# Two-stage layer-norm prologue spread into the main loop, and a new row-to-partition layout for adj, x and out

A Trainium2 kernel in raw Bass, reviewed for correctness before it was run.

## The reference

~~~python
import numpy as np
import jax
import jax.numpy as jnp
def _softmax(x, axis=-1):
    return jax.nn.softmax(x, axis=axis)
def _gelu(x):
    return jax.nn.gelu(x, approximate=True)
def _silu(x):
    return jax.nn.silu(x)
def _sigmoid(x):
    return jax.nn.sigmoid(x)
def _layernorm(x, axis=-1, eps=1e-5):
    m = jnp.mean(x, axis=axis, keepdims=True)
    v = jnp.var(x, axis=axis, keepdims=True)
    return (x - m) / jnp.sqrt(v + eps)
def _scatter_add(tgt, idx, src, axis=0):
    return tgt.at[idx].add(src)
def _segment_sum(src, seg, n):
    return jax.ops.segment_sum(src, seg, n)
kernel_name = 'mk_adj_preln_d1_adj_64_278616'
def setup_inputs(seed: int = 0):
    np.random.seed(seed)
    _w = jnp.asarray
    def _rec_inputs():
        import jax
        import jax.numpy as jnp
        _gk = jax.random.key(seed)
        x = -9.806e-05 + 1 * jax.random.normal(jax.random.fold_in(_gk, 1), (4096, 64), jnp.float32)
        _a = jax.random.bernoulli(jax.random.fold_in(_gk, 2), 0.000976562, (4096, 4096))
        _af = _a.astype(jnp.float32)
        adj = _af
        return x, adj
    x, adj = _rec_inputs()
    def _L0_gnn_setup():
        import jax, jax.numpy as jnp
        import numpy as np
        N, D_IN, D_OUT = (8192, 64, 64)
        MAX_NEIGH = 100
        DECAY = 0.5
        key = jax.random.key(seed)
        k1, k2, k3, k4 = jax.random.split(key, 4)
        stdv = 1.0 / np.sqrt(D_OUT)
        inputs = {'input': jax.random.normal(k1, (N, D_IN), dtype=jnp.float32), 'adj': jax.random.randint(k2, (N, N), 0, 2).astype(jnp.float32), 'weight': jax.random.uniform(k3, (D_IN, D_OUT), minval=-stdv, maxval=stdv, dtype=jnp.float32), 'bias': jax.random.uniform(k4, (D_OUT,), minval=-stdv, maxval=stdv, dtype=jnp.float32)}
        return inputs
    _L0_gnn_all = _L0_gnn_setup()
    _L0_gnn_in = {k: v for k, v in _L0_gnn_all.items() if k in ('weight', 'bias', )}
    del _L0_gnn_all
    return {
        "x": x,
        "adj": adj,
        "L0_gnn_weight": _L0_gnn_in["weight"],
        "L0_gnn_bias": _L0_gnn_in["bias"],
    }
def reference(x, adj, L0_gnn_weight, L0_gnn_bias):
    import jax
    import jax.numpy as jnp
    def _L0_gnn_ref(input, adj, weight, bias):
        import jax, jax.numpy as jnp
        import numpy as np
        N, D_IN, D_OUT = (8192, 64, 64)
        MAX_NEIGH = 100
        DECAY = 0.5
        support = input @ weight
        mask = (adj != 0).astype(support.dtype)
        rank = jnp.cumsum(mask, axis=1)
        deg = rank[:, -1:]
        k = jnp.minimum(deg, float(MAX_NEIGH))
        pos = rank - (deg - k)
        w = mask * jnp.where(pos > 0, DECAY ** (k - pos), 0.0)
        out = w @ support + bias
        return out
    h = jnp.maximum(_layernorm(x, axis=-1), 0.0)
    x = x + _L0_gnn_ref(h, adj, L0_gnn_weight, L0_gnn_bias)
    return x
_drawn_inputs = setup_inputs
def setup_inputs(seed=0):
    import zlib
    import numpy as np
    out = dict(_drawn_inputs(seed))
    spreads = {}
    factors = {}
    for name, (base, spread) in spreads.items():
        noise = np.random.default_rng([zlib.crc32(name.encode()), seed]).standard_normal(out[name].shape)
        drawn = base * np.exp(spread * noise) if base else spread * noise
        out[name] = jnp.asarray(drawn.astype(out[name].dtype))
    for name, factor in factors.items():
        out[name] = (out[name] * factor).astype(out[name].dtype)
    return out
~~~

## The kernel before

This version passed the check below.

~~~python
from contextlib import ExitStack
import concourse.bass as bass
from concourse import mybir
from concourse.alu_op_type import AluOpType as ALU
P = 128
MAX_NEIGH = 100
EPS = 1e-5
PARTS = 3
def decayed_neighbour_layer(nc, x, adj, weight, bias, out):
    F32, BF16, I16 = mybir.dt.float32, mybir.dt.bfloat16, mybir.dt.int16
    ACT = mybir.ActivationFunctionType
    X = mybir.AxisListType.X
    N, D = x.shape
    TILES = 8
    GROUPS = 2
    GT = TILES // GROUPS
    GR = GT * P
    ROWS = TILES * P
    SUPERS = N // ROWS
    BC = P - 1
    BLOCKS = N // BC
    TAIL = N - BLOCKS * BC
    CB = 2
    BUFS = 4
    CHUNKS = BLOCKS // CB
    CW = TAIL + CB * BC
    LB = BUFS * CB
    LOOPS = BLOCKS // LB
    ALL = BLOCKS + 1
    STEPS = GROUPS * ALL
    W3 = PARTS * D
    ONE = 1 << 7
    FULL = MAX_NEIGH * ONE
    SHIFT = 127 - MAX_NEIGH
    XT = N // P
    SETS = [(b, LB) for b in range(ALL - LB, 0, -LB)] + [(0, 1)]
    PIECES = [slice(ALL - LB, ALL), slice(0, ALL - LB)]
    POOL_SETS = (2, 3)
    assert TAIL == 32 and BLOCKS % LB == 0
    ctx = ExitStack()
    with ctx:
        def sb(name, shape, dt):
            return ctx.enter_context(nc.sbuf_tensor(name, shape, dt))
        def sem(name):
            return ctx.enter_context(nc.semaphore(name))
        adj_sb = sb("adj_sb", [P, BUFS, TILES, CW], F32)
        mask_t = sb("mask_t", [P, 2, ROWS], BF16)
        mask_tail = sb("mask_tail", [P, ROWS], BF16)
        wts = sb("wts", [P, 2, ROWS], BF16)
        wts_tail = sb("wts_tail", [P, ROWS], BF16)
        sp = sb("sp", [P, ALL, W3], BF16)
        xs = sb("xs", [P, ALL, D], F32)
        xb = sb("xb", [P, XT * D], F32)
        xc = sb("xc", [P, ALL, D], F32)
        sq = sb("sq", [P, ALL, D], F32)
        h_t = sb("h_t", [P, 2, LB // 2, P], F32)
        sup = sb("sup", [P, ALL, D], F32)
        acc_sb = sb("acc_sb", [P, TILES, PARTS, D], F32)
        out_sb = sb("out_sb", [P, XT * D], F32)
        stat = sb("stat", [P, 8, ALL], F32)
        bias_sb = sb("bias_sb", [P, D], F32)
        w2 = sb("w2", [P, P], F32)
        ident = sb("ident", [P, P], F32)
        ident_h = sb("ident_h", [P, P], BF16)
        cnt_w = sb("cnt_w", [P, P], BF16)
        cnt_tail = sb("cnt_tail", [P, P], BF16)
        tr_ps = [ctx.enter_context(nc.psum_tensor(f"tr_ps{g}", [P, 1024], BF16)) for g in range(GROUPS)]
        cnt_ps = ctx.enter_context(nc.psum_tensor("cnt_ps", [P, GROUPS, 512], F32))
        acc_ps = ctx.enter_context(nc.psum_tensor("acc_ps", [P, TILES // 2, 512], F32))
        x_zeroed = sem("x_zeroed")
        rows_zeroed = sem("rows_zeroed")
        mask_tail_zeroed = sem("mask_tail_zeroed")
        warm = sem("warm")
        x_landed = [sem("x_landed0"), sem("x_landed1")]
        x_tail_landed = sem("x_tail_landed")
        small_landed = sem("small_landed")
        adj_landed = [sem(f"adj_landed{i}") for i in range(BUFS)]
        out_landed = sem("out_landed")
        last_out_landed = sem("last_out_landed")
        const_step = sem("const_step")
        ident_ready = sem("ident_ready")
        const_ready = sem("const_ready")
        w_zeroed = sem("w_zeroed")
        w_landed = sem("w_landed")
        mean_step = sem("mean_step")
        centred = [sem(f"centred{e}") for e in range(len(SETS))]
        squared = sem("squared")
        summed = sem("summed")
        norm_step = [sem("norm_step0"), sem("norm_step1")]
        root_ready = sem("root_ready")
        xc_transposed = sem("xc_transposed")
        ht_ready = sem("ht_ready")
        sup_product = sem("sup_product")
        sup_ready = sem("sup_ready")
        split_step = [sem("split_step0"), sem("split_step1")]
        first_parts_ready = sem("first_parts_ready")
        more_parts_ready = sem("more_parts_ready")
        tr_done = sem("tr_done")
        first_masks_ready = sem("first_masks_ready")
        carry_ready = sem("carry_ready")
        counted = sem("counted")
        wts_ready = sem("wts_ready")
        product_done = [sem("product_done0"), sem("product_done1")]
        acc_read = [sem("acc_read0"), sem("acc_read1")]
        xb_ready = sem("xb_ready")
        pool_sum = sem("pool_sum")
        last_sum = sem("last_sum")
        block = ctx.enter_context(nc.Block())
        def of_set(e):
            return slice(SETS[e][0], sum(SETS[e]))
        def centre(eng, e):
            eng.wait_ge(mean_step, 2 * e + 2)
            if eng is not nc.vector:
                eng.wait_ge(x_landed[1], 32)
                eng.wait_ge(rows_zeroed, 1)
            eng.tensor_tensor(xc[:, of_set(e)], xs[:, of_set(e)], per_row(stat[:, 1, of_set(e)], D), ALU.subtract
                              ).then_inc(centred[e], 1)
        def split(eng, who, e, k):
            step = split_step[who]
            blk = of_set(e)
            eng.wait_ge(norm_step[who], 6)
            eng.wait_ge(sup_ready, e + 1)
            eng.tensor_tensor(sup[:, blk], sup[:, blk], per_row(stat[:, 7, blk], D), ALU.mult).then_inc(step, 1)
            eng.wait_ge(step, 4 * k + 1)
            eng.tensor_copy(sp[:, blk, 0:D], sup[:, blk]).then_inc(step, 1)
            eng.wait_ge(step, 4 * k + 2)
            eng.tensor_tensor(sup[:, blk], sup[:, blk], sp[:, blk, 0:D], ALU.subtract).then_inc(step, 1)
            eng.wait_ge(step, 4 * k + 3)
            eng.tensor_copy(sp[:, blk, D:2 * D], sup[:, blk]).then_inc(step, 1)
            eng.wait_ge(step, 4 * k + 4)
            return eng.tensor_tensor(sp[:, blk, 2 * D:W3], sup[:, blk], sp[:, blk, D:2 * D], ALU.subtract)
        @block.sync
        def _(sp_):
            by_block = x[TAIL:N, :].rearrange("(b p) d -> p b d", p=BC)
            for i, blocks in enumerate((slice(BLOCKS - LB, BLOCKS), slice(0, BLOCKS - LB))):
                for p0, p1 in ((0, 112), (112, BC)):
                    sp_.dma_start(xs[1 + p0:1 + p1, 1 + blocks.start:1 + blocks.stop], by_block[p0:p1, blocks]
                                  ).then_inc(x_landed[i], 16)
            sp_.wait_ge(x_zeroed, 2)
            sp_.dma_start(xs[0:TAIL, 0], x[0:TAIL, :]).then_inc(x_tail_landed, 16)
            with sp_.Fori(0, SUPERS) as s:
                row0 = sp_.snap(s * ROWS)
                for c in range(CHUNKS):
                    if c == BUFS - 1:
                        free = STEPS
                    else:
                        free = (STEPS if c >= BUFS else 0) + GROUPS * CB * ((c - BUFS) % CHUNKS + 1)
                    sp_.wait_ge(tr_done, s * STEPS + free)
                    sp_.nop(nofuse=True)
                    hi = N - c * CB * BC
                    lo = 0 if c == CHUNKS - 1 else hi - CB * BC - 1
                    rows = adj[bass.ds(row0, ROWS), lo:hi]
                    sp_.dma_start(adj_sb[:, c % BUFS, :, CW - (hi - lo):CW], rows.rearrange("(t p) c -> p t c", p=P)
                                  ).then_inc(adj_landed[c % BUFS], 16)
            sp_.wait_ge(adj_landed[0], 16 * SUPERS * CHUNKS // BUFS)
            sp_.sem_inc(adj_landed[0], 16)
            for g in range(GROUPS):
                t0 = (SUPERS - 1) * TILES + g * GT
                sp_.wait_ge(last_sum, PARTS * (g + 1))
                sp_.dma_start(out[t0 * P:(t0 + GT) * P, :].rearrange("(t p) d -> p t d", p=P),
                              out_sb[:, t0 * D:(t0 + GT) * D].rearrange("p (t d) -> p t d", d=D)
                              ).then_inc(last_out_landed, 16)
            sp_.wait_ge(last_out_landed, 16 * GROUPS)
        @block.gpsimd
        def _(pool):
            pool.sem_inc(pool_sum, 1)
            pool.memset(w2[:], 0.0).then_inc(w_zeroed, 1)
            pool.memset(xs[0:1, 1:ALL - LB], 0.0).then_inc(rows_zeroed, 1)
            steps = [0]
            def const(instruction):
                instruction.then_inc(const_step, 1)
                steps[0] += 1
                pool.wait_ge(const_step, steps[0])
            def diagonal(tile, op, fill, base=0):
                n = tile.shape[1]
                const(pool.affine_select(out=tile, in_=tile, compare_op=op, fill=fill, base=base,
                                         pattern=[[-1, n]], channel_multiplier=1))
            const(pool.memset(ident[:], 0.0))
            diagonal(ident[:], ALU.not_equal, 1.0)
            pool.sem_inc(ident_ready, 1)
            const(pool.memset(ident_h[:], 0.0))
            diagonal(ident_h[:], ALU.not_equal, 1.0)
            const(pool.memset(cnt_w[:], -float(ONE)))
            diagonal(cnt_w[:], ALU.is_gt, 0.0)
            diagonal(cnt_w[:], ALU.not_equal, float(FULL))
            const(pool.memset(cnt_w[0:1, :], -1.0))
            const(pool.memset(cnt_w[:, 0:1], float(ONE)))
            const(pool.memset(cnt_w[0:1, 0:1], 1.0))
            const(pool.memset(cnt_tail[:], -float(ONE)))
            diagonal(cnt_tail[:], ALU.is_gt, 0.0)
            diagonal(cnt_tail[:], ALU.not_equal, float(FULL))
            const(pool.memset(cnt_tail[TAIL:TAIL + 1, :], -1.0))
            const(pool.memset(cnt_tail[:, TAIL:P], 0.0))
            pool.sem_inc(const_ready, 1)
            for e in POOL_SETS:
                centre(pool, e)
            pool.dma_start(bias_sb[:], bias.rearrange("(a d) -> a d", a=1).broadcast_to([P, D])).then_inc(small_landed, 16)
            pool.dma_start(xb[:].rearrange("p (t d) -> p t d", d=D), x.rearrange("(t p) d -> p t d", p=P)
                           ).then_inc(small_landed, 16)
            for e in range(1, len(SETS)):
                split(pool, 1, e, e - 1).then_inc(more_parts_ready, 1)
            pool.wait_ge(small_landed, 32)
            x3 = xb[:].rearrange("p (t d) -> p t d", d=D)
            pool.tensor_tensor(x3, x3, bias_sb[:].unsqueeze(1).broadcast_to([P, XT, D]), ALU.add).then_inc(xb_ready, 1)
            pool.wait_ge(xb_ready, 1)
            with pool.Fori(0, SUPERS - 1) as s:
                row0, col0 = pool.snap(s * ROWS), pool.snap(s * (TILES * D))
                pool.wait_ge(acc_read[0], s + 1)
                pool.wait_ge(acc_read[1], s + 1)
                pool.nop(nofuse=True)
                rows = out_sb[:, bass.ds(col0, TILES * D)].rearrange("p (t d) -> p t d", d=D)
                for k in range(PARTS):
                    other = xb[:, bass.ds(col0, TILES * D)].rearrange("p (t d) -> p t d", d=D) if k == 0 else rows
                    if k:
                        pool.wait_ge(pool_sum, s * PARTS + k + 1)
                        pool.nop(nofuse=True)
                    pool.tensor_tensor(rows, acc_sb[:, :, k], other, ALU.add).then_inc(pool_sum, 1)
                pool.wait_ge(pool_sum, s * PARTS + PARTS + 1)
                pool.nop(nofuse=True)
                pool.dma_start(out[bass.ds(row0, ROWS), :].rearrange("(t p) d -> p t d", p=P), rows
                               ).then_inc(out_landed, 16)
            pool.wait_ge(out_landed, 16 * (SUPERS - 1))
        @block.scalar
        def _(act):
            act.wait_ge(w_zeroed, 1)
            for i in range(2):
                act.dma_start(w2[i * D:(i + 1) * D, i * D:(i + 1) * D], weight).then_inc(w_landed, 16)
            act.wait_ge(warm, 1)
            act.activation(stat[:, 3, 0:1], stat[:, 3, 0:1], ACT.Sqrt).then_inc(warm, 1)
            def square(e):
                act.wait_ge(centred[e], 1)
                act.activation(sq[:, of_set(e)], xc[:, of_set(e)], ACT.Square).then_inc(squared, 1)
            def root(i):
                act.wait_ge(norm_step[i], 1)
                act.wait_ge(warm, 2)
                act.activation(stat[:, 3, PIECES[i]], stat[:, 2, PIECES[i]], ACT.Sqrt).then_inc(root_ready, 1)
            def bring(e):
                b0, nb = SETS[e]
                act.wait_ge(sup_product, e + 1)
                act.copy(sup[:, b0:b0 + nb], acc_ps[:, e % 4, 0:nb * D].rearrange("p (b d) -> p b d", d=D)
                         ).then_inc(sup_ready, 1)
            square(0)
            for e, (b, n) in enumerate(SETS):
                pairs, parts = (n + 1) // 2, P if n > 1 else D
                act.wait_ge(xc_transposed, e + 1)
                act.activation(h_t[0:parts, e % 2, 0:pairs],
                               cnt_ps[0:parts, e % 2, 0:pairs * P].rearrange("p (t r) -> p t r", r=P),
                               ACT.Relu).then_inc(ht_ready, 1)
                if e == 0:
                    root(0)
                else:
                    square(e)
                    bring(e - 1)
            bring(len(SETS) - 1)
            root(1)
            def encode(base, n, dst):
                for g in range(GROUPS):
                    act.wait_ge(counted, base + (n * GROUPS + g + 1))
                    cols = slice(g * GR, (g + 1) * GR)
                    act.activation(dst[:, cols].bitcast(I16), cnt_ps[0:dst.shape[0], g], ACT.Relu
                                   ).then_inc(wts_ready, 1)
            def rest_of_row(base):
                with act.Fori(1, LOOPS) as q:
                    for t in range(LB):
                        encode(base + q * (LB * GROUPS), t, wts[:, t % 2])
                encode(base, BLOCKS, wts_tail[:])
            for t in range(LB):
                encode(0, t, wts[:, t % 2])
            with act.Fori(0, SUPERS - 1) as s:
                base = s * STEPS
                rest_of_row(base)
                for t in range(LB):
                    encode(base + STEPS, t, wts[:, t % 2])
                    if t == 0:
                        act.wait_ge(product_done[1], s + 1)
                        act.wait_ge(pool_sum, s * PARTS + 1)
                        act.copy(acc_sb[:, GT:TILES].rearrange("p (a t) k d -> p a (t k d)", a=2),
                                 acc_ps[:, 2:4, 0:2 * W3]).then_inc(acc_read[1], 1)
            rest_of_row((SUPERS - 1) * STEPS)
        @block.vector
        def _(dve):
            def group(tile, g):
                return tile[:, g * GR:(g + 1) * GR]
            def masks(base, n, t, g):
                dve.wait_ge(tr_done, base + (STEPS + n * GROUPS + g + 1))
                dst, rows = (mask_tail, TAIL) if t is None else (mask_t[:, t % 2], P)
                return dve.tensor_scalar(dst[0:rows, g * GR:(g + 1) * GR], tr_ps[g][0:rows, 0:GR], 0.0, None,
                                         ALU.not_equal)
            def carry(base, n, t, g, tail=False):
                dve.wait_ge(wts_ready, base + (n * GROUPS + g + 1))
                dst = mask_tail[TAIL:TAIL + 1] if tail else mask_t[0:1, (t + 1) % 2]
                dve.tensor_scalar(dst[:, g * GR:(g + 1) * GR], wts[0:1, t % 2, g * GR:(g + 1) * GR].bitcast(I16),
                                  float(FULL), None, ALU.min).then_inc(carry_ready, 1)
            def no_carry(g):
                dve.memset(mask_t[0:1, 0, g * GR:(g + 1) * GR], 0.0).then_inc(carry_ready, 1)
            def mean(e):
                at = of_set(e)
                if e == 0:
                    dve.wait_ge(x_landed[0], 32)
                    dve.wait_ge(x_zeroed, 1)
                elif SETS[e][0] > 0:
                    dve.wait_ge(x_landed[1], 32)
                    dve.wait_ge(rows_zeroed, 1)
                else:
                    dve.wait_ge(x_tail_landed, 16)
                    dve.wait_ge(x_zeroed, 2)
                dve.tensor_reduce(stat[:, 0, at], xs[:, at], X, ALU.add).then_inc(mean_step, 1)
                dve.wait_ge(mean_step, 2 * e + 1)
                dve.tensor_scalar(stat[:, 1, at], stat[:, 0, at], 1.0 / D, None, ALU.mult).then_inc(mean_step, 1)
            def sum_squares(e):
                dve.wait_ge(squared, e + 1)
                dve.tensor_reduce(stat[:, 6, of_set(e)], sq[:, of_set(e)], X, ALU.add).then_inc(summed, 1)
            def variance(i):
                at = PIECES[i]
                dve.wait_ge(summed, len(SETS) if i else 1)
                dve.tensor_scalar(stat[:, 2, at], stat[:, 6, at], 1.0 / D, EPS, ALU.mult, ALU.add
                                  ).then_inc(norm_step[i], 1)
            def scale(i):
                at, step = PIECES[i], norm_step[i]
                dve.wait_ge(root_ready, i + 1)
                dve.reciprocal(stat[:, 4, at], stat[:, 3, at]).then_inc(step, 1)
                dve.wait_ge(step, 2)
                dve.tensor_tensor(stat[:, 5, at], stat[:, 4, at], stat[:, 4, at], ALU.mult).then_inc(step, 1)
                dve.wait_ge(step, 3)
                dve.tensor_tensor(stat[:, 6, at], stat[:, 5, at], stat[:, 2, at], ALU.mult).then_inc(step, 1)
                dve.wait_ge(step, 4)
                dve.tensor_scalar(stat[:, 5, at], stat[:, 6, at], -0.5 * 2 ** SHIFT, 1.5 * 2 ** SHIFT, ALU.mult, ALU.add
                                  ).then_inc(step, 1)
                dve.wait_ge(step, 5)
                dve.tensor_tensor(stat[:, 7, at], stat[:, 5, at], stat[:, 4, at], ALU.mult).then_inc(step, 1)
            dve.memset(xs[0:1, ALL - LB:ALL], 0.0).then_inc(x_zeroed, 1)
            dve.memset(xs[:, 0], 0.0).then_inc(x_zeroed, 1)
            dve.memset(stat[:, 3, 0:1], 1.0).then_inc(warm, 1)
            dve.memset(mask_tail[:], 0.0).then_inc(mask_tail_zeroed, 1)
            mean(0)
            centre(dve, 0)
            sum_squares(0)
            variance(0)
            mean(1)
            centre(dve, 1)
            scale(0)
            mean(2)
            mean(3)
            mean(4)
            centre(dve, 4)
            split(dve, 0, 0, 0).then_inc(first_parts_ready, 1)
            for e in range(1, len(SETS)):
                sum_squares(e)
            variance(1)
            for t in range(2):
                for g in range(GROUPS):
                    masks(0, t, t, g).then_inc(first_masks_ready, 1)
            for g in range(GROUPS):
                dve.wait_ge(first_masks_ready, 2 * GROUPS)
                no_carry(g)
            scale(1)
            dve.wait_ge(mask_tail_zeroed, 1)
            def rest_of_row(base):
                with dve.Fori(1, LOOPS - 1) as q:
                    inner = base + q * (LB * GROUPS)
                    for t in range(LB):
                        for g in range(GROUPS):
                            masks(inner, t + 2, t, g)
                            carry(inner, t, t, g)
                for t in range(LB):
                    n = BLOCKS - LB + t
                    for g in range(GROUPS):
                        if t < LB - 2:
                            masks(base, n + 2, t, g)
                        elif t == LB - 2:
                            masks(base, BLOCKS, None, g)
                        else:
                            masks(base, ALL, 0, g)
                        carry(base, n, t, g, tail=t == LB - 1)
                for g in range(GROUPS):
                    masks(base, ALL + 1, 1, g)
                    no_carry(g)
            for t in range(LB):
                for g in range(GROUPS):
                    masks(0, t + 2, t, g)
                    carry(0, t, t, g)
            with dve.Fori(0, SUPERS - 1) as s:
                base = s * STEPS
                rest_of_row(base)
                for t in range(LB):
                    for g in range(GROUPS):
                        masks(base + STEPS, t + 2, t, g)
                        carry(base + STEPS, t, t, g)
                    if t == 0:
                        dve.wait_ge(product_done[0], s + 1)
                        dve.wait_ge(pool_sum, s * PARTS + 1)
                        dve.tensor_copy(acc_sb[:, 0:GT].rearrange("p (a t) k d -> p a (t k d)", a=2),
                                        acc_ps[:, 0:2, 0:2 * W3]).then_inc(acc_read[0], 1)
            rest_of_row((SUPERS - 1) * STEPS)
            dve.wait_ge(xb_ready, 1)
            for g in range(GROUPS):
                dve.wait_ge(product_done[g], SUPERS)
                t0 = (SUPERS - 1) * TILES + g * GT
                cols = slice(t0 * D, (t0 + GT) * D)
                half = out_sb[:, cols].rearrange("p (a t d) -> p a t d", a=2, d=D)
                parts = acc_ps[:, 2 * g:2 * g + 2, 0:2 * W3].rearrange("p a (t k d) -> p a t k d", t=2, d=D)
                for k in range(PARTS):
                    if k:
                        dve.wait_ge(last_sum, PARTS * g + k)
                    other = xb[:, cols].rearrange("p (a t d) -> p a t d", a=2, d=D) if k == 0 else half
                    dve.tensor_tensor(half, parts[:, :, :, k], other, ALU.add).then_inc(last_sum, 1)
        @block.tensor
        def _(pe):
            pe.sem_inc(tr_done, STEPS)
            pe.wait_ge(ident_ready, 1)
            def transpose_set(e):
                b, n = SETS[e]
                pe.wait_ge(centred[e], 1)
                if e >= 2:
                    pe.wait_ge(ht_ready, e - 1)
                for t in range((n + 1) // 2):
                    k = min(2, n)
                    last = pe.transpose(cnt_ps[0:k * D, e % 2, t * P:(t + 1) * P],
                                        xc[:, b + 2 * t:b + 2 * t + k].rearrange("p b d -> p (b d)"), ident[:])
                last.then_inc(xc_transposed, 1)
            def multiply_set(e):
                b, n = SETS[e]
                pe.wait_ge(ht_ready, e + 1)
                if e >= 4:
                    pe.wait_ge(sup_ready, e - 3)
                for t in range((n + 1) // 2):
                    k = min(2, n)
                    last = pe.matmul(acc_ps[:, e % 4, 2 * t * D:(2 * t + k) * D],
                                     h_t[0:k * D, e % 2, t], w2[0:k * D, 0:k * D], start=True, stop=True)
                last.then_inc(sup_product, 1)
            def transpose(base, landed, n, t, g):
                if t is not None and t % CB == 0 and g == 0:
                    pe.wait_ge(adj_landed[t // CB], landed)
                if t is None:
                    buf, col = BUFS - 1, 0
                else:
                    buf, col = t // CB, TAIL - 1 + (CB - 1 - t % CB) * BC
                for i in range(GT):
                    words = adj_sb[:, buf, g * GT + i, col:col + P].bitcast(BF16).rearrange("p (c h) -> p c h", h=2)
                    last = pe.transpose(tr_ps[g][:, i * P:(i + 1) * P], words[:, :, 1], ident_h[:])
                last.then_inc(tr_done, 1)
            def count(base, n, t, g):
                pe.wait_ge(carry_ready, base + (n * GROUPS + g + 1))
                if t is None:
                    mm = pe.matmul(cnt_ps[:, g], cnt_tail[:], mask_tail[:, g * GR:(g + 1) * GR],
                                   start=True, stop=True)
                else:
                    mm = pe.matmul(cnt_ps[:, g], cnt_w[:], mask_t[:, t % 2, g * GR:(g + 1) * GR],
                                   start=True, stop=True)
                mm.then_inc(counted, 1)
            def product(b, t, g, first=False):
                for i in range(g * GT, (g + 1) * GT):
                    if t is None:
                        lhs, rhs = wts_tail[:, i * P:(i + 1) * P], sp[:, b]
                    else:
                        lhs, rhs = wts[:, t % 2, i * P:(i + 1) * P], sp[:, b]
                    last = pe.matmul(acc_ps[:, i // 2, (i % 2) * W3:(i % 2 + 1) * W3], lhs, rhs,
                                     start=first and i % 2 == 0, stop=True, skip_group_check=True)
                return last
            def first_transposes(t):
                for g in range(GROUPS):
                    if t:
                        pe.wait_ge(first_masks_ready, g + 1)
                    transpose(0, 16, t, t, g)
            transpose_set(0)
            pe.wait_ge(w_landed, 32)
            multiply_set(0)
            transpose_set(1)
            pe.wait_ge(const_ready, 1)
            for e in range(2, len(SETS)):
                transpose_set(e)
                multiply_set(e - 1)
            first_transposes(0)
            multiply_set(len(SETS) - 1)
            first_transposes(1)
            pe.wait_ge(first_parts_ready, 1)
            pe.wait_ge(sup_ready, len(SETS))
            def first_body(base, lands, after=None):
                for t in range(LB):
                    for g in range(GROUPS):
                        if t == 0 and after is not None:
                            pe.wait_ge(wts_ready, base + (g - GROUPS + 1))
                        count(base, t, t, g)
                        transpose(base, lands + (16 if t + 2 < LB else 32), t + 2, (t + 2) % LB, g)
                        if t == 0 and after is not None:
                            product(0, None, g).then_inc(product_done[g], 1)
                        if t == 1 and after is not None:
                            pe.wait_ge(acc_read[g], after)
                        if t:
                            product(ALL - t, t - 1, g, first=t == 1)
            def rest_of_row(base, lands):
                with pe.Fori(1, LOOPS - 1) as q:
                    inner = base + q * (LB * GROUPS)
                    for t in range(LB):
                        if t == 1:
                            pe.wait_ge(more_parts_ready, q)
                        for g in range(GROUPS):
                            count(inner, t, t, g)
                            transpose(inner, lands + q * 16 + (16 if t + 2 < LB else 32), t + 2, (t + 2) % LB, g)
                            product((ALL - t) - q * LB, t - 1, g)
                for t in range(LB):
                    n = BLOCKS - LB + t
                    if t == 1:
                        pe.wait_ge(more_parts_ready, len(SETS) - 1)
                    for g in range(GROUPS):
                        count(base, n, t, g)
                        if t < LB - 2:
                            transpose(base, lands + 16 * LOOPS, n + 2, t + 2, g)
                        elif t == LB - 2:
                            transpose(base, None, BLOCKS, None, g)
                        else:
                            transpose(base, lands + 16 * (LOOPS + 1), ALL, 0, g)
                        product(ALL - n, t - 1, g)
                for g in range(GROUPS):
                    count(base, BLOCKS, None, g)
                    transpose(base, None, ALL + 1, 1, g)
                    product(1, LB - 1, g)
            row_lands = 16 * CHUNKS // BUFS
            first_body(0, 0)
            with pe.Fori(0, SUPERS - 1) as s:
                rest_of_row(s * STEPS, s * row_lands)
                first_body(s * STEPS + STEPS, s * row_lands + row_lands, after=s + 1)
            rest_of_row((SUPERS - 1) * STEPS, (SUPERS - 1) * row_lands)
            for g in range(GROUPS):
                pe.wait_ge(wts_ready, (SUPERS - 1) * STEPS + (STEPS - GROUPS + g + 1))
                product(0, None, g).then_inc(product_done[g], 1)
def per_row(ap, n):
    return ap.unsqueeze(2).broadcast_to([ap.shape[0], ap.shape[1], n])
_INS = ["x", "adj", "L0_gnn_weight", "L0_gnn_bias"]
def kernel(**inputs):
    import numpy as np
    import concourse.bacc as bacc
    from concourse.bass_utils import run_bass_kernel_spmd as run
    nc = bacc.Bacc("TRN2", target_bir_lowering=False, num_devices=1)
    arrays, args = {}, []
    for name in _INS:
        a = np.ascontiguousarray(inputs[name])
        arrays[f"in_{name}"] = a
        args.append(nc.dram_tensor(f"in_{name}", a.shape, mybir.dt.from_np(a.dtype), kind="ExternalInput").ap())
    args.append(nc.dram_tensor("out_x", inputs["x"].shape, mybir.dt.float32, kind="ExternalOutput").ap())
    decayed_neighbour_layer(nc, *args)
    return run(nc, [arrays], core_ids=[0]).results[0]["out_x"]
~~~

## The change

The prologue normalises the first two block sets together, from their own x transfer. The remaining squares, sums, variance and root move into the first trips of the encode and mask loops, so counting starts sooner. The pool engine also splits set 1 before it issues the bias and x loads. Rows of a 1024-row super-tile are now laid out as `(p t)`, so each partition holds eight consecutive rows and the x and out transfers move longer contiguous runs.

~~~diff
--- before.py
+++ after.py
@@ -33,9 +33,10 @@
     FULL = MAX_NEIGH * ONE
     SHIFT = 127 - MAX_NEIGH
     XT = N // P
     SETS = [(b, LB) for b in range(ALL - LB, 0, -LB)] + [(0, 1)]
-    PIECES = [slice(ALL - LB, ALL), slice(0, ALL - LB)]
+    EARLY = 2
+    PIECES = [slice(SETS[EARLY - 1][0], ALL), slice(0, SETS[EARLY - 1][0])]
     POOL_SETS = (2, 3)
     assert TAIL == 32 and BLOCKS % LB == 0
     ctx = ExitStack()
     with ctx:
@@ -70,9 +71,9 @@
         x_zeroed = sem("x_zeroed")
         rows_zeroed = sem("rows_zeroed")
         mask_tail_zeroed = sem("mask_tail_zeroed")
         warm = sem("warm")
-        x_landed = [sem("x_landed0"), sem("x_landed1")]
+        x_landed = [sem(f"x_landed{i}") for i in range(3)]
         x_tail_landed = sem("x_tail_landed")
         small_landed = sem("small_landed")
         adj_landed = [sem(f"adj_landed{i}") for i in range(BUFS)]
         out_landed = sem("out_landed")
@@ -110,16 +111,18 @@
             return slice(SETS[e][0], sum(SETS[e]))
         def centre(eng, e):
             eng.wait_ge(mean_step, 2 * e + 2)
             if eng is not nc.vector:
-                eng.wait_ge(x_landed[1], 32)
+                eng.wait_ge(x_landed[min(e, 2)], 32)
                 eng.wait_ge(rows_zeroed, 1)
             eng.tensor_tensor(xc[:, of_set(e)], xs[:, of_set(e)], per_row(stat[:, 1, of_set(e)], D), ALU.subtract
                               ).then_inc(centred[e], 1)
+        def early(e):
+            return 0 if e < EARLY else 1
         def split(eng, who, e, k):
             step = split_step[who]
             blk = of_set(e)
-            eng.wait_ge(norm_step[who], 6)
+            eng.wait_ge(norm_step[early(e)], 6)
             eng.wait_ge(sup_ready, e + 1)
             eng.tensor_tensor(sup[:, blk], sup[:, blk], per_row(stat[:, 7, blk], D), ALU.mult).then_inc(step, 1)
             eng.wait_ge(step, 4 * k + 1)
             eng.tensor_copy(sp[:, blk, 0:D], sup[:, blk]).then_inc(step, 1)
@@ -131,9 +134,10 @@
             return eng.tensor_tensor(sp[:, blk, 2 * D:W3], sup[:, blk], sp[:, blk, D:2 * D], ALU.subtract)
         @block.sync
         def _(sp_):
             by_block = x[TAIL:N, :].rearrange("(b p) d -> p b d", p=BC)
-            for i, blocks in enumerate((slice(BLOCKS - LB, BLOCKS), slice(0, BLOCKS - LB))):
+            for i, blocks in enumerate((slice(BLOCKS - LB, BLOCKS), slice(BLOCKS - 2 * LB, BLOCKS - LB),
+                                        slice(0, BLOCKS - 2 * LB))):
                 for p0, p1 in ((0, 112), (112, BC)):
                     sp_.dma_start(xs[1 + p0:1 + p1, 1 + blocks.start:1 + blocks.stop], by_block[p0:p1, blocks]
                                   ).then_inc(x_landed[i], 16)
             sp_.wait_ge(x_zeroed, 2)
@@ -149,16 +153,16 @@
                     sp_.nop(nofuse=True)
                     hi = N - c * CB * BC
                     lo = 0 if c == CHUNKS - 1 else hi - CB * BC - 1
                     rows = adj[bass.ds(row0, ROWS), lo:hi]
-                    sp_.dma_start(adj_sb[:, c % BUFS, :, CW - (hi - lo):CW], rows.rearrange("(t p) c -> p t c", p=P)
+                    sp_.dma_start(adj_sb[:, c % BUFS, :, CW - (hi - lo):CW], rows.rearrange("(p t) c -> p t c", p=P)
                                   ).then_inc(adj_landed[c % BUFS], 16)
             sp_.wait_ge(adj_landed[0], 16 * SUPERS * CHUNKS // BUFS)
             sp_.sem_inc(adj_landed[0], 16)
             for g in range(GROUPS):
                 t0 = (SUPERS - 1) * TILES + g * GT
                 sp_.wait_ge(last_sum, PARTS * (g + 1))
-                sp_.dma_start(out[t0 * P:(t0 + GT) * P, :].rearrange("(t p) d -> p t d", p=P),
+                sp_.dma_start(out[N - ROWS:N, :].rearrange("(p t) d -> p t d", p=P)[:, g * GT:(g + 1) * GT],
                               out_sb[:, t0 * D:(t0 + GT) * D].rearrange("p (t d) -> p t d", d=D)
                               ).then_inc(last_out_landed, 16)
             sp_.wait_ge(last_out_landed, 16 * GROUPS)
         @block.gpsimd
@@ -193,12 +197,13 @@
             const(pool.memset(cnt_tail[:, TAIL:P], 0.0))
             pool.sem_inc(const_ready, 1)
             for e in POOL_SETS:
                 centre(pool, e)
+            split(pool, 1, 1, 0).then_inc(more_parts_ready, 1)
             pool.dma_start(bias_sb[:], bias.rearrange("(a d) -> a d", a=1).broadcast_to([P, D])).then_inc(small_landed, 16)
-            pool.dma_start(xb[:].rearrange("p (t d) -> p t d", d=D), x.rearrange("(t p) d -> p t d", p=P)
-                           ).then_inc(small_landed, 16)
-            for e in range(1, len(SETS)):
+            pool.dma_start(xb[:].rearrange("p (s c) -> p s c", s=SUPERS),
+                           x.rearrange("(s p t) d -> p s (t d)", p=P, t=TILES)).then_inc(small_landed, 16)
+            for e in range(2, len(SETS)):
                 split(pool, 1, e, e - 1).then_inc(more_parts_ready, 1)
             pool.wait_ge(small_landed, 32)
             x3 = xb[:].rearrange("p (t d) -> p t d", d=D)
             pool.tensor_tensor(x3, x3, bias_sb[:].unsqueeze(1).broadcast_to([P, XT, D]), ALU.add).then_inc(xb_ready, 1)
@@ -216,9 +221,9 @@
                         pool.nop(nofuse=True)
                     pool.tensor_tensor(rows, acc_sb[:, :, k], other, ALU.add).then_inc(pool_sum, 1)
                 pool.wait_ge(pool_sum, s * PARTS + PARTS + 1)
                 pool.nop(nofuse=True)
-                pool.dma_start(out[bass.ds(row0, ROWS), :].rearrange("(t p) d -> p t d", p=P), rows
+                pool.dma_start(out[bass.ds(row0, ROWS), :].rearrange("(p t) d -> p t d", p=P), rows
                                ).then_inc(out_landed, 16)
             pool.wait_ge(out_landed, 16 * (SUPERS - 1))
         @block.scalar
         def _(act):
@@ -246,14 +251,14 @@
                 act.activation(h_t[0:parts, e % 2, 0:pairs],
                                cnt_ps[0:parts, e % 2, 0:pairs * P].rearrange("p (t r) -> p t r", r=P),
                                ACT.Relu).then_inc(ht_ready, 1)
                 if e == 0:
+                    square(1)
                     root(0)
-                else:
-                    square(e)
+                    bring(0)
+                elif e >= 2:
                     bring(e - 1)
             bring(len(SETS) - 1)
-            root(1)
             def encode(base, n, dst):
                 for g in range(GROUPS):
                     act.wait_ge(counted, base + (n * GROUPS + g + 1))
                     cols = slice(g * GR, (g + 1) * GR)
@@ -265,8 +270,12 @@
                         encode(base + q * (LB * GROUPS), t, wts[:, t % 2])
                 encode(base, BLOCKS, wts_tail[:])
             for t in range(LB):
                 encode(0, t, wts[:, t % 2])
+                if t < len(SETS) - EARLY:
+                    square(EARLY + t)
+                elif t == len(SETS) - EARLY + 2:
+                    root(1)
             with act.Fori(0, SUPERS - 1) as s:
                 base = s * STEPS
                 rest_of_row(base)
                 for t in range(LB):
@@ -298,9 +307,9 @@
                 if e == 0:
                     dve.wait_ge(x_landed[0], 32)
                     dve.wait_ge(x_zeroed, 1)
                 elif SETS[e][0] > 0:
-                    dve.wait_ge(x_landed[1], 32)
+                    dve.wait_ge(x_landed[min(e, 2)], 32)
                     dve.wait_ge(rows_zeroed, 1)
                 else:
                     dve.wait_ge(x_tail_landed, 16)
                     dve.wait_ge(x_zeroed, 2)
@@ -311,9 +320,9 @@
                 dve.wait_ge(squared, e + 1)
                 dve.tensor_reduce(stat[:, 6, of_set(e)], sq[:, of_set(e)], X, ALU.add).then_inc(summed, 1)
             def variance(i):
                 at = PIECES[i]
-                dve.wait_ge(summed, len(SETS) if i else 1)
+                dve.wait_ge(summed, len(SETS) if i else EARLY)
                 dve.tensor_scalar(stat[:, 2, at], stat[:, 6, at], 1.0 / D, EPS, ALU.mult, ALU.add
                                   ).then_inc(norm_step[i], 1)
             def scale(i):
                 at, step = PIECES[i], norm_step[i]
@@ -331,30 +340,25 @@
             dve.memset(xs[0:1, ALL - LB:ALL], 0.0).then_inc(x_zeroed, 1)
             dve.memset(xs[:, 0], 0.0).then_inc(x_zeroed, 1)
             dve.memset(stat[:, 3, 0:1], 1.0).then_inc(warm, 1)
             dve.memset(mask_tail[:], 0.0).then_inc(mask_tail_zeroed, 1)
-            mean(0)
-            centre(dve, 0)
-            sum_squares(0)
+            for e in range(EARLY):
+                mean(e)
+                centre(dve, e)
+            for e in range(EARLY):
+                sum_squares(e)
             variance(0)
-            mean(1)
-            centre(dve, 1)
             scale(0)
-            mean(2)
-            mean(3)
-            mean(4)
-            centre(dve, 4)
+            for e in range(EARLY, len(SETS)):
+                mean(e)
+            centre(dve, len(SETS) - 1)
             split(dve, 0, 0, 0).then_inc(first_parts_ready, 1)
-            for e in range(1, len(SETS)):
-                sum_squares(e)
-            variance(1)
             for t in range(2):
                 for g in range(GROUPS):
                     masks(0, t, t, g).then_inc(first_masks_ready, 1)
             for g in range(GROUPS):
                 dve.wait_ge(first_masks_ready, 2 * GROUPS)
                 no_carry(g)
-            scale(1)
             dve.wait_ge(mask_tail_zeroed, 1)
             def rest_of_row(base):
                 with dve.Fori(1, LOOPS - 1) as q:
                     inner = base + q * (LB * GROUPS)
@@ -378,8 +382,14 @@
             for t in range(LB):
                 for g in range(GROUPS):
                     masks(0, t + 2, t, g)
                     carry(0, t, t, g)
+                if 1 <= t <= len(SETS) - EARLY:
+                    sum_squares(EARLY + t - 1)
+                elif t == len(SETS) - EARLY + 1:
+                    variance(1)
+                elif t == len(SETS) - EARLY + 3:
+                    scale(1)
             with dve.Fori(0, SUPERS - 1) as s:
                 base = s * STEPS
                 rest_of_row(base)
                 for t in range(LB):
~~~

## The check

The check is the build for the chip, then a run in the instruction-level simulator with its race detector on. The run must end, and the outputs must be finite and agree with the reference within bounds. The ways it can end:

A. it passes
B. a data race: two accesses to the same memory (SBUF, PSUM or DRAM) that nothing orders, a PSUM bank conflict among them
C. a semaphore race: a wait that different increments can meet, or an increment or clear that is not ordered with a wait and can change what the wait sees
D. deadlock or hang: instructions wait on each other for ever, whether the build finds the cycle, the simulator stops, or the run times out
E. NaN or inf turns up in an output or on the way
F. wrong values: finite, but they differ from the reference by more than the check allows
G. a read of memory that was never written or still holds another tile's data, or an access out of bounds
H. the build refuses the kernel: no space, an operand or instruction that the hardware rules do not allow, or a check of the builder such as low-precision accumulation
I. the chip stops the program with an error

## The review, before the run

Constants: SUPERS=4, BLOCKS=32, ALL=33, LB=8, STEPS=66. SETS are (25,8), (17,8), (9,8), (1,8), (0,1). With EARLY=2, PIECES are 17:33 and 0:17, which are exactly sets 0–1 and sets 2–4.

**Loads of xs.** Three pairs of DMAs fill xs blocks 25:33, 17:25 and 1:17, and each pair raises its own `x_landed[i]` to 32. `x_landed[min(e, 2)]` maps sets 1, 2 and 3 to 1, 2 and 2, which is right. Row 0 stays covered by `x_zeroed` and `rows_zeroed` (1:25). Set 4 keeps `x_tail_landed`.

**Prologue cycle hunt.**
- ACT runs square(0), h_t(0), square(1), root(0), bring(0). square(1) needs `centred[1]`, and root(0) needs variance(0).
- DVE runs mean and centre of sets 0 and 1, then sum_squares(0) and (1), before variance(0). It needs nothing from bring. variance(0) waits for summed 2, and exactly two increments precede it.
- PE multiply_set(0) needs only `ht_ready` 1 and `w_landed`, so bring(0) is met. The DVE split of set 0 follows.
- Pool centres sets 2 and 3 before `split(pool, 1, 1, 0)`, so transpose_set(2) does not wait behind that split. bring(1) then raises `sup_ready` to 2. No cycle.

**h_t reuse.** Buffer e%2 is rewritten in ACT trip e, and multiply_set(e-2) must have finished by then. bring(0) comes in trip 0, bring(1) in trip 2 and bring(2) in trip 3, each before trip e = 2, 3, 4 rewrites the buffer. Skipping bring in trip 1 is harmless.

**Deferred statistics.**
- ACT runs square(2), (3), (4) after encodes 0, 1, 2, and root(1) after encode 5.
- DVE runs sum_squares(2), (3), (4) after carries 1, 2, 3, variance(1) after carry 4 and scale(1) after carry 6.
- root(1) needs carry 4 only, and encode 5 also needs carry 4 only. scale(1) needs root(1), which precedes encode 6. No loop closes.
- `squared` and `summed` reach 5 in set order. `norm_step[i]` reaches 6 as one variance plus five scale steps.
- stat row 6 columns 0:17 do not meet the 17:33 columns that scale(0) reuses.

**Split counts.** `norm_step[early(e)]` gives set 1 piece 0, whose `stat[:, 7, 17:25]` scale(0) has written. Pool's k runs 0, 1, 2, 3, so `split_step[1]` waits run 1..16 against sixteen increments. `more_parts_ready` reaches 1 without scale(1). PE first asks for 1 at q=1 (block 24, set 1) and for 2 at q=2 (block 16, set 2). The last wait is for 4. All are reachable.

**Lost ordering.** The DVE no longer waits for all squares before the masks. The PE still holds `pe.wait_ge(sup_ready, len(SETS))` before counting. That covers every ACT read of cnt_ps and acc_ps from the prologue, so those PSUM banks are not overwritten early.

**Layout.** adj row s·1024+8p+t lands in partition p, tile t. xb from `"(s p t) d -> p s (t d)"` puts the same row at column s·512+64t. The loop stores use `(p t)`. The last stores select tiles 4g to 4g+3 of the same view, matching `t0*D` in out_sb. Neighbour columns, and so xs, sup and sp, are untouched. The permutation only reorders independent output rows. t and d are adjacent in memory, so the merge is legal.

**Other.** One more semaphore leaves about 51, below the 256 on the core, of which some are reserved. Buffer sizes and PSUM layout are unchanged. Every piece of stat is written before it is read. Numerics are the same operations in another order of issue.

**Least trust.** The two final out stores now write interleaved row groups of one DRAM range, and g=1 does not wait for g=0 to land. The bytes are disjoint (rows 8p+0..3 against 8p+4..7), so only a detector working on bounding ranges would object.

Chances: A 89%, B 4%, C 1%, D 2%, E 0.5%, F 1.5%, G 0.5%, H 1%, I 0.5%.

Forecast: A.

## The result

The version passed the check.

## Which parts matter

Each of these was run through the same check:

- the change without its part at lines 114 to 121 (from `eng.wait_ge(x_landed[1], 32)`) of the kernel before: passed the check
- the change without its part at lines 135 to 160 (from `for i, blocks in enumerate((slice(BLOCKS - LB, BLOCKS), slice(0, BLOCK`) of the kernel before: deadlocked ("DeadlockException: Deadlock detected! / simulate(): machine quiescent with 17 timeline(s) still parked — deadlock: /   core 0 I-108: parked on SemWait { wait: SyncWait { sync_type: semaphore, id: 139, ant_name: Some("tr_done"), wait_mode: sem_ge_reg, wait_value: None, wait_reg: Some("SP_tmp_105") }, receive_overhead_ns: 0 }")
- the change without its part at lines 197 to 255 (from `pool.dma_start(bias_sb[:], bias.rearrange("(a d) -> a d", a=1).broadca`) of the kernel before: deadlocked ("DeadlockException: Deadlock detected! / simulate(): machine quiescent with 12 timeline(s) still parked — deadlock: /   core 0 I-110: parked on SemWait { wait: SyncWait { sync_type: semaphore, id: 139, ant_name: Some("tr_done"), wait_mode: sem_ge_reg, wait_value: None, wait_reg: Some("SP_tmp_107") }, receive_overhead_ns: 0 }")

## Why

**The prologue cycle.** variance(0) now waits for both early sets: `dve.wait_ge(summed, len(SETS) if i else EARLY)`. On ACT, `square(1)` stands directly before `root(0)`. That order closes the risk.

The run without the part at lines 197 to 255 puts the old order back, and it deadlocked. On ACT, root(0) then stands in trip e = 0 and square(1) only in trip e = 1. On DVE, `sum_squares(1)` stands before variance(0). ACT waits at root(0) for `norm_step[0]`, which variance(0) raises. DVE waits at sum_squares(1) for `squared` to reach 2, which square(1) raises. Neither can move.

mean(2) lies behind that on DVE, so `centred[2]` stays 0 and PE stops in transpose_set(2), ahead of first_transposes(0). The printed waiter on `tr_done` is downstream. PE starts that semaphore at 66; SP's waits for c = 0 to 3 ask for 52, 56, 60 and 66, and c = 4 asks for 70.

**The third x load.** Sets 2 and 3 wait in `dve.wait_ge(x_landed[min(e, 2)], 32)`, so a load must raise `x_landed[2]`. The run without lines 135 to 160 keeps two load groups, so nothing raises it. On DVE, scale(0) passes and mean(2) stops. PE stops at transpose_set(2), and SP again parks on `tr_done`.

**What is not needed to pass.** The run without lines 114 to 121 passed. There Pool's centre of sets 2 and 3 waits on `x_landed[1]`, but `eng.wait_ge(mean_step, 2 * e + 2)` already follows DVE's wait on `x_landed[2]`. Pool's split of set 1 then waits for `norm_step[1]`. scale(1) runs after carry 6 of the first row, before PE first asks for `more_parts_ready` at t = 1 of q = 1. The new gate only allows an earlier start.

**Pool order.** `split(pool, 1, 1, 0)` waits for `sup_ready` 2. bring(1) needs multiply_set(1), which stands after transpose_set(2) on PE, which needs Pool's centre of set 2. The centres come first on Pool. Swapping the two would hang (not run).

**Deferred statistics.** variance(1) follows carry 4, and root(1) follows encode 5, so root(1) finds its count. scale(1) follows carry 6, and root(1) precedes encode 6. Moving variance(1) behind carry 6 would close a cycle: carry 6 needs encode 6, which stands behind root(1) (not run).

**h_t reuse.** bring(0), in trip 0, waits for multiply_set(0) before trip 2 rewrites buffer 0. bring(1) and bring(2) do the same for trips 3 and 4. All five brings remain, so `pe.wait_ge(sup_ready, len(SETS))` is met and still keeps the counts off PSUM that ACT has not read.

**Layout.** The adj load, xb, the loop store and the last stores all place row s·1024 + 8p + t in partition p, tile t. One of them left as `(t p)` would pair sums with other rows and give finite wrong values (not run).

**What the evidence leaves open.** Both deadlocked runs also mixed the two layouts but stopped before any value could show it. Their messages print only one waiter, so the cycle and the missing increment above come from the code. Layout and deferral rest on the two passing runs, which both contain them, and these counts. No run shows a gain in speed.

## On a chip

No run on a chip is shown, so real timing, accuracy there and any speed gain stay open. The DMA page of the Trainium skill says that only the full semaphore count means all data has landed; the changed code keeps to this by waiting for 32 on each pair of x loads.

## The review in hindsight

The forecast was right. The deciding step was the trace of ACT's order, "square(1), root(0), bring(0)", against "variance(0) waits for summed 2, and exactly two increments precede it". The run without lines 197 to 255 deadlocked, and undoing exactly that order gives a cycle in the code. The check that "each pair raises its own `x_landed[i]` to 32" was likewise borne out: with the third load group gone, the run hung.

The trace of Pool's centres ahead of the split of set 1, and the count placing root(1) and scale(1) between carries and encodes, closed two further hang paths from code alone.

The review did not separate waits that the pass depends on from waits that it can do without. The new gates in centre and split turned out to be unnecessary for passing, which follows from `mean_step` and from where scale(1) stands. This is an omission, not an error. The place named for least trust, the two interleaved last stores, held under the race detector, as its disjoint row groups predicted.

## What to carry to other kernels

When a stage is made to wait for more producers, check on the other engine that each new producer stands before that engine's own wait on the stage. When one semaphore is split into several, find the increment for every new index before trusting the waits. A deadlock message may print a waiter far downstream, so trace back to the first wait that no instruction still able to run can satisfy. A part that can be left out with the check still passing was not needed to pass; look for an ordering in the code that already covers it before treating it as unneeded on a chip.
